# A change to a kernel

A Trainium2 kernel in raw Bass. Each change is traced through the code before it is run; then its result is given, and at the end why.

## The inputs

From the reference program:

~~~python
kernel_name = 'mk_flamingo_gated_d1_seqx_r4_f5b802'
~~~

The reference program's inputs, by name, type and shape:

~~~text
x: float32 [4, 512, 512]
ctx_512: float32 [4, 512, 128]
g_xattn: float32 [1]
g_ffn: float32 [1]
L0_xattn_Wq: float32 [128, 128]
L0_xattn_Wk: float32 [128, 128]
L0_xattn_gamma_raw: float32 []
L0_ffn_gate_w: float32 [8, 512]
L0_ffn_w1: float32 [8, 1024, 512]
L0_ffn_w2: float32 [8, 512, 1024]
L0_ffn_w3: float32 [8, 1024, 512]
~~~

## The kernel

This version passes the check below. Parts that the changes do not touch are left out, as marked.

~~~python
from contextlib import ExitStack
import concourse.bass as bass
from concourse import mybir
F32 = mybir.dt.float32
F32R = mybir.dt.float32r
BF16 = mybir.dt.bfloat16
I8 = mybir.dt.int8
I32 = mybir.dt.int32
U32 = mybir.dt.uint32
ALU = mybir.AluOpType
ACT = mybir.ActivationFunctionType
AX = mybir.AxisListType
P = 128
B, N, D = 4, 512, 512
TOKENS = B * N
TB = N // P
TILES = B * TB
HALF = TILES // 2
KTH = int(N * 0.3)
SIM_SCALE = 1.0 / (32.0 ** 0.5 * 4.0)
EPS = 1e-5
XBUFS = 3
EARLY = 2
E, I = 8, 1024
DC = D // P
IC = I // P
COLS = 512
REGION = TOKENS + P
META = D
ROW = D + E + 1
GROUPS, OPS, OPW = 3, 4, 1024
SEARCH = 4
ON_VECTOR = 2
WINDOW = 8
AIM = KTH - (WINDOW + 1) / 2
ON_POOL = 10
BIG = 3.0e38
W2_BY_ACT = 2
MOST_BLOCKS = 2 * TOKENS // P + E
def build(nc, x, ctxT, wqT, wkT, gateT, weights, gains, out):
    routed = nc.dram_tensor("routed", (E * REGION, ROW), F32).ap()
# ... lines 42 to 45 left out
    with stack:
        def sb(name, shape, dt=F32, on=stack):
            return on.enter_context(nc.sbuf_tensor(name, shape, dt))
        def sem(name):
            return stack.enter_context(nc.semaphore(name))
# ... lines 51 to 53 left out
        ident = sb("ident", [P, P])
# ... lines 55 to 64 left out
        part1 = ExitStack()
        S = sb("S", [P, TILES, N], F32, part1)
        work = sb("work", [P, 4096 + TB * ROW + 2 * D], F32, part1)
        xb_own = sb("xb_own", [P, XBUFS - 1, TB, D], F32, part1)
        rows_own = sb("rows_own", [P, TB, ROW], F32, part1)
# ... lines 70 to 87 left out
        act_sum = sb("act_sum", [P, TILES], F32, part1)
        is_low = sb("is_low", [P, HALF, 2], I32, part1)
        is_high = sb("is_high", [P, HALF, 2], I32, part1)
        in_window = sb("in_window", [P, TILES], I32, part1)
        span = sb("span", [P, HALF, 2], F32, part1)
        frac = sb("frac", [P, HALF], F32, part1)
# ... lines 94 to 99 left out
        settled = sb("settled", [P, 1], F32, part1)
        settled_i = sb("settled_i", [P, 1], I32, part1)
        max8 = sb("max8", [P, 8], F32, part1)
        ln_stats = sb("ln_stats", [P, TB, 6], F32, part1)
        ln_mv = sb("ln_mv", [P, 2, B, TB, 2], F32, part1)
        ln_v = sb("ln_v", [P, 2, B, TB], F32, part1)
        ln_r = sb("ln_r", [P, 2, B, TB], F32, part1)
        ln_m = sb("ln_m", [P, 2, B, TB], F32, part1)
        ln_s = sb("ln_s", [P, B, TB], F32, part1)
        ln_o = sb("ln_o", [P, 2, B, TB], F32, part1)
        score = sb("score", [P, TB, E], F32, part1)
        best = sb("best", [P, TB, 8], F32, part1)
        best_at = sb("best_at", [P, TB, 8], U32, part1)
        best_f = sb("best_f", [P, TB, 2], F32, part1)
        lead = sb("lead", [P, TB, 2], F32, part1)
        share = sb("share", [P, TB, 2], F32, part1)
        expert_no = sb("expert_no", [P, TB, 2, E], F32, part1)
        chosen = sb("chosen", [P, TB, 2, E], F32, part1)
        weighed = sb("weighed", [P, TB, 2, E], F32, part1)
        mask = sb("mask", [P, TB, E], BF16, part1)
        before = sb("before", [P, B + 1, E], BF16, part1)
        mask_sum = sb("mask_sum", [P, E], F32, part1)
        region_row = sb("region_row", [P, TB, E], F32, part1)
        place = sb("place", [P, TB, E], F32, part1)
        place_of = sb("place_of", [P, TB, 2, E], F32, part1)
        place_f = sb("place_f", [P, TB, 2], F32, part1)
        place_i = sb("place_i", [P, 2, TB, 2], I32, part1)
        token_no = sb("token_no", [P, TILES], I32, part1)
        blk_i = sb("blk_i", [P, E], I32, part1)
        blk_j = sb("blk_j", [P, E], I32, part1)
        blk_f = sb("blk_f", [P, E], F32, part1)
        blk_1 = sb("blk_1", [P, E], F32, part1)
        table_f = sb("table_f", [P, 5 * E], F32, part1)
        part1.close()
        xtile = sb("xtile", [P, ROW])
        xT_hi = sb("xT_hi", [P, DC, P], F32R)
        xT_lo = sb("xT_lo", [P, DC, P], F32R)
        hT_hi = sb("hT_hi", [P, 2, COLS], F32R)
        hT_lo = sb("hT_lo", [P, 2, COLS], F32R)
        act_g = sb("act_g", [P, 2, COLS])
        h = sb("h", [P, 2, COLS])
        y = sb("y", [P, D])
        w_hi.append(sb("w2_hi", [P, OPS, OPW], F32R))
        w_lo.append(sb("w2_lo", [P, OPS, OPW], F32R))
        ctx_sb = work[:, 0:2048].rearrange("p (b n) -> p b n", b=B)
        QT, KT = ([work[:, first + 512 * k:first + 512 * (k + 1)] for k in range(2)] for first in (3072, 4096))
        flags = [work[:, 3072 + 256 * k:3328 + 256 * k].bitcast(BF16) for k in range(ON_VECTOR)]
        signs = [work[:, 3840 + 128 * k:3968 + 128 * k].bitcast(I8) for k in range(2 * (HALF - ON_VECTOR))]
        masked = [work[:, N * k:N * (k + 1)] for k in range(ON_POOL + 4)]
        below = [raw[:, 2, TB * D + 128 * k:TB * D + 128 * (k + 1)].bitcast(I8) for k in range(TILES)]
        left_over = masked[0]
        A = [work[:, 2048 * k:2048 * (k + 1)].rearrange("p (i n) -> p i n", i=TB) for k in range(2)]
        rows = [rows_own, work[:, 4096:4096 + TB * ROW].rearrange("p (i n) -> p i n", i=TB)]
        xfT = [work[:, 4096 + TB * ROW + D * k:4096 + TB * ROW + D * (k + 1)] for k in range(2)]
        xb = [xb_own[:, k, :, :] for k in range(XBUFS - 1)] + [raw[:, 2, 0:TB * D].rearrange("p (i n) -> p i n", i=TB)]
        bank = [stack.enter_context(nc.psum_tensor(f"bank{k}", [P, COLS], F32)) for k in range(8)]
        GATE, UP, Y_BANK, X_BANK = (0, 2), (1, 3), 7, 6
        H_BANK = (4, 5)
        scores_ps = bank[6][:, 0:TB * E].rearrange("p (i e) -> p i e", e=E)
        rank_ps = bank[7][:, 0:TB * E].rearrange("p (i e) -> p i e", e=E)
        total_ps = bank[0][:, 0:E]
        settled_ps = bank[6][0:1, 64:65]
        wqk_in, gate_in, gain_in_s = sem("wqk_in"), sem("gate_in"), sem("gain_in_s")
        ctx_in = [sem(f"ctx_in{b}") for b in range(B)]
        x_in = [sem(f"x_in{k}") for k in range(XBUFS)]
        raw_in = [sem(f"raw_in{q}") for q in range(GROUPS)]
        raw_in_0 = [sem(f"raw_in_0_{q}") for q in range(GROUPS)]
        consts = sem("consts")
        qk_mm, qk_out, sim_mm, sim_out = sem("qk_mm"), sem("qk_out"), sem("sim_mm"), sem("sim_out")
        sim_moments, sd_set = sem("sim_moments"), sem("sd_set")
        probe_set = [sem("probe_set0"), sem("probe_set1")]
        act_counted = [sem("act_counted0"), sem("act_counted1")]
        probe_final, flagged, masked_own, masked_pool = sem("probe_final"), sem("flagged"), sem("masked_own"), sem("masked_pool")
        own_counted, all_counted = sem("own_counted"), sem("all_counted")
        settled_set, settled_mm, thr_set = sem("settled_set"), sem("settled_mm"), sem("thr_set")
        gains_act, gains_set = sem("gains_act"), sem("gains_set")
        ln1_stats, ln2_stats, base_set = sem("ln1_stats"), sem("ln2_stats"), sem("base_set")
        ln1_set, ln2_set, pads_in = sem("ln1_set"), sem("ln2_set"), sem("pads_in")
        sig_set, A_set, AA_mm, x1_set = sem("sig_set"), sem("A_set"), sem("AA_mm"), sem("x1_set")
        x1_stored = [sem(f"x1_stored{k}") for k in range(XBUFS)]
        rows_set, xfT_mm, xfT_out, scores_mm = sem("rows_set"), sem("xfT_mm"), sem("xfT_out"), sem("scores_mm")
        lead_set, share_set, mask_set, rank_mm = sem("lead_set"), sem("share_set"), sem("mask_set"), sem("rank_mm")
        place_set, routed_in, total_mm = sem("place_set"), [sem(f"routed_in{b}") for b in range(B)], sem("total_mm")
        table_set, pool_step = sem("table_set"), sem("pool_step")
        hi_set = [sem(f"hi_set{q}") for q in range(GROUPS)]
# ... lines 185 to 192 left out
        def entry(eng, row, e, least, most):
            return eng.value_load(table[0:1, bass.ds(e + row * E, 1)], min_val=least, max_val=most)
        def blocks(eng, e):
            first = entry(eng, 0, e, 0, MOST_BLOCKS - 1)
            end = entry(eng, 1, e, 1, MOST_BLOCKS)
            return eng.Fori(first, end)
        block = stack.enter_context(nc.Block())
        @block.sync
        def _(sp):
            sp.dma_start(wq[:, :], wqT).then_inc(wqk_in, 16)
            sp.dma_start(wk[:, :], wkT).then_inc(wqk_in, 16)
            for b in range(B):
                sp.dma_start(ctx_sb[:, b, :], ctxT[:, b, :]).then_inc(ctx_in[b], 16)
            for b in range(XBUFS):
                sp.dma_start(xb[b][:, :, :], x_tiles[b]).then_inc(x_in[b], 16)
            sp.dma_start(gate_w[:, :, :], gateT).then_inc(gate_in, 16)
            for q in range(2):
                sp.dma_start(raw[:, q, :], w_groups[0, q]).then_inc(raw_in_0[q], 16)
            for b in range(B):
                k = b % XBUFS
                sp.wait_ge(x1_set, TB * (b + 1))
                sp.dma_start(out_tiles[b], xb[k][:, :, :]).then_inc(x1_stored[k], 16)
                if b + XBUFS < B:
                    sp.wait_ge(x1_stored[k], 16)
                    sp.wait_ge(rows_set, b + 1)
                    sp.dma_start(xb[k][:, :, :], x_tiles[b + XBUFS]).then_inc(x_in[k], 16)
            sp.wait_ge(x1_stored[XBUFS - 1], 16)
            sp.wait_ge(routed_in[XBUFS - 1], 16 * 2 * TB)
            sp.dma_start(raw[:, 2, :], w_groups[0, 2]).then_inc(raw_in_0[2], 16)
            sp.wait_ge(table_set, 1)
            with sp.Fori(0, E) as e:
                at = entry(sp, 4, e, 0, E * REGION - P)
                sp.dma_start(routed[bass.ds(at, P), :], pad[:, :]).then_inc(pads_in, 16)
                sp.wait_ge(pads_in, e * 16 + 16)
                for b in range(B):
                    sp.wait_ge(routed_in[b], 16 * 2 * TB)
                first = entry(sp, 0, e, 0, MOST_BLOCKS - 1)
                some = entry(sp, 3, e, 1, REGION // P)
                with sp.Fori(0, some) as j:
                    sp.wait_ge(xtile_free, first + j + 1)
                    sp.dma_start(xtile[:, :], routed[bass.ds(e * REGION + j * P, P), :]).then_inc(xtile_in, 16)
            end = sp.value_load(table[0:1, 2 * E - 1:2 * E], min_val=1, max_val=MOST_BLOCKS)
            sp.wait_ge(xtile_free, end + 1)
            sp.dma_start(xtile[:, :], routed[0:P, :]).then_inc(xtile_in, 16)
        @block.gpsimd
        def _(pool):
            nc.gpsimd.memset(half_pow[:, :], 0.5)
            nc.gpsimd.memset(rsqrt_pow[:, :], -0.5)
            nc.gpsimd.memset(ident[:, :], 0.0)
            nc.gpsimd.memset(no_shift[:, :], 0)
            nc.gpsimd.memset(upper[:, :], 1.0)
# ... lines 244 to 246 left out
            nc.gpsimd.memset(before[:, 0, :], 0.0)
            nc.gpsimd.iota(rank8[:, :, :], [[0, TILES], [1, 8]], 1, 0, allow_small_or_imprecise_dtypes=True)
            nc.gpsimd.iota(expert_no[:, :, :, :], [[0, 2 * TB], [1, E]], 0, 0, allow_small_or_imprecise_dtypes=True)
            nc.gpsimd.iota(region_row[:, :, :], [[0, TB], [REGION, E]], 0, 0, allow_small_or_imprecise_dtypes=True)
            nc.gpsimd.iota(token_no[:, :], [[P, TILES]], 0, 1)
            pool.drain()
            nc.gpsimd.affine_select(out=ident[:, :], in_=ident[:, :], compare_op=ALU.not_equal, fill=1.0,
                                    base=0, pattern=[[-1, P]], channel_multiplier=1)
            nc.gpsimd.affine_select(out=upper[:, :], in_=upper[:, :], compare_op=ALU.is_gt, fill=0.0,
                                    base=0, pattern=[[1, P]], channel_multiplier=-1)
            nc.gpsimd.iota(pad[:, ROW - 1:ROW].bitcast(I32), [[0, 1]], TOKENS, 1)
            pool.drain()
            nc.gpsimd.memset(small[:, 0:1], 0.0).then_inc(consts, 1)
            pool.wait_ge(consts, 1)
            pool.dma_start(out[TOKENS:TOKENS + P, :], pad[:, 0:D]).then_inc(y_added, 16)
            for half in range(2):
                ts = slice(half * HALF, (half + 1) * HALF)
                pool.wait_ge(sim_moments, half + 1)
                nc.gpsimd.tensor_tensor(sim_sd[:, ts], sim_mv[:, ts, 1], half_pow[:, ts], ALU.pow).then_inc(sd_set, 1)
            steps = [0]
            def then(instruction):
                steps[0] += 1
                instruction.then_inc(pool_step, 1)
                pool.wait_ge(pool_step, steps[0])
            def scales(k, b, stats, done):
                pool.wait_ge(stats, b + 1)
                then(nc.gpsimd.tensor_scalar(ln_v[:, k, b, :], ln_mv[:, k, b, :, 1], EPS, 1.0, ALU.add, ALU.mult))
                then(nc.gpsimd.tensor_tensor(ln_r[:, k, b, :], ln_v[:, k, b, :], rsqrt_pow[:, :], ALU.pow))
                then(nc.gpsimd.tensor_tensor(ln_m[:, k, b, :], ln_r[:, k, b, :], ln_mv[:, k, b, :, 0], ALU.mult))
                if k == 0:
                    nc.gpsimd.tensor_scalar(ln_s[:, b, :], ln_r[:, k, b, :], c1, 1.0, ALU.mult, ALU.add)
                nc.gpsimd.tensor_scalar(ln_o[:, k, b, :], ln_m[:, k, b, :], neg_c1 if k == 0 else -1.0, 1.0,
                                        ALU.mult, ALU.mult).then_inc(done, 1)
            def route(b):
                pool.wait_ge(place_set, b + 1)
                for i in range(TB):
                    for k in range(2):
                        nc.gpsimd.indirect_dma_start(
                            routed, bass.IndirectOffsetOnAxis(ap=place_i[:, b % 2, i, k:k + 1], axis=0),
                            rows[b % 2][:, i, :], None, bounds_check=E * REGION - 1, oob_is_err=True,
                        ).then_inc(routed_in[b], 16)
            pool.wait_ge(gains_set, 1)
            for b in range(EARLY):
                scales(0, b, ln1_stats, ln1_set)
                pool.drain()
                for i in range(TB):
                    nc.gpsimd.tensor_scalar(xb[b][:, i, :], xb[b][:, i, :], ln_s[:, b, i:i + 1],
                                            ln_o[:, 0, b, i:i + 1], ALU.mult, ALU.add).then_inc(base_set, 1)
            for n in range(ON_POOL):
                pool.wait_ge(flagged, n + 1)
                nc.gpsimd.tensor_tensor(masked[n], masked[n], S[:, TILES - ON_POOL + n, :], ALU.add).then_inc(masked_pool, 1)
            for q in range(2):
                for j in range(OPS):
                    pool.wait_ge(hi_set[q], j + 1)
                    nc.gpsimd.tensor_tensor(w_lo[q][:, j, :], raw[:, q, j * OPW:(j + 1) * OPW], w_hi[q][:, j, :].bitcast(F32),
                                            ALU.subtract).then_inc(lo_set[q], 1)
            scales(0, 2, ln1_stats, ln1_set)
            scales(1, 0, ln2_stats, ln2_set)
            scales(1, 1, ln2_stats, ln2_set)
            for b in range(B):
                route(b)
                if b == 0:
                    scales(0, 3, ln1_stats, ln1_set)
                if b + 2 < B:
# ... lines 311 to 313 left out
            pool.wait_ge(y_added, 16)
            for k in range(XBUFS):
                pool.wait_ge(x1_stored[k], 16 * len(range(k, B, XBUFS)))
            def add_blocks(e):
                with blocks(pool, e) as g:
                    pool.wait_ge(y_set, g + 1)
                    nc.gpsimd.tensor_tensor(y_row[:, :], token_out[:, :], no_shift[:, :], ALU.add)
                    pool.drain()
                    nc.gpsimd.indirect_dma_start(
                        out, bass.IndirectOffsetOnAxis(ap=y_row[:, 0:1], axis=0), y[:, :], None,
                        bounds_check=TOKENS + P - 1, oob_is_err=True, compute_op=ALU.add,
                    ).then_inc(y_added, 16)
            def split_w2(e):
                pool.wait_ge(raw_in[2], e * 16 + 16)
                nc.gpsimd.tensor_tensor(arrived[:, :], no_shift[:, :], no_shift[:, :], ALU.add)
                for j in range(OPS):
                    if j >= W2_BY_ACT:
                        nc.gpsimd.tensor_scalar(w_hi[2][:, j, :], raw[:, 2, j * OPW:(j + 1) * OPW], 1.0, 1.0, ALU.mult, ALU.mult).then_inc(hi_set[2], 1)
                    pool.wait_ge(hi_set[2], e * OPS + OPS + j + 1)
                    nc.gpsimd.tensor_tensor(w_lo[2][:, j, :], raw[:, 2, j * OPW:(j + 1) * OPW], w_hi[2][:, j, :].bitcast(F32),
                                            ALU.subtract).then_inc(lo_set[2], 1)
            with pool.Fori(0, E - 1) as e:
                for q in range(GROUPS):
                    pool.wait_ge(lo_set[q], OPS * e + OPS)
                    pool.dma_start(raw[:, q, :], w_groups[bass.ds(e + 1, 1), q, :, :].squeeze(0)).then_inc(raw_in[q], 16)
                add_blocks(e)
                split_w2(e)
            add_blocks(E - 1)
            end = pool.value_load(table[0:1, 2 * E - 1:2 * E], min_val=1, max_val=MOST_BLOCKS)
            pool.wait_ge(y_added, end * 16 + 16)
        @block.tensor
        def _(pe):
            pe.wait_ge(wqk_in, 32)
            def project(b):
                pe.wait_ge(ctx_in[b], 16)
                nc.tensor.matmul(bank[4 + b % 2 * 2][:, :], wq[:, :], ctx_sb[:, b, :], start=True, stop=True)
                nc.tensor.matmul(bank[5 + b % 2 * 2][:, :], wk[:, :], ctx_sb[:, b, :], start=True, stop=True).then_inc(qk_mm, 1)
            project(0)
            project(1)
            for b in range(B):
                pe.wait_ge(qk_out, b + 1)
                for i in range(TB):
                    if b > 0:
                        pe.wait_ge(sim_out, TB * (b - 1) + i + 1)
                    nc.tensor.matmul(bank[i][:, :], QT[b % 2][:, i * P:(i + 1) * P], KT[b % 2], start=True, stop=True).then_inc(sim_mm, 1)
                if b + 2 < B:
                    project(b + 2)
            pe.wait_ge(settled_set, 1)
            pe.wait_ge(consts, 1)
            nc.tensor.matmul(settled_ps, ones_f[:, :], settled[:, :], start=True, stop=True).then_inc(settled_mm, 1)
            def add_transposed(b, tiles):
                At = A[b % 2]
                pe.wait_ge(A_set, b + 1)
                for i in tiles:
                    if b > 0:
                        pe.wait_ge(x1_set, TB * (b - 1) + i + 1)
                    nc.tensor.matmul(bank[i][:, :], ident[:, :], At[:, i, :], start=True, stop=False)
                    for j in range(TB):
                        last = nc.tensor.matmul(bank[i][:, j * P:(j + 1) * P], At[:, j, i * P:(i + 1) * P],
                                                ident[:, :], start=False, stop=(j == TB - 1))
                    last.then_inc(AA_mm, 1)
            def scores(b):
                pe.wait_ge(rows_set, b + 1)
                if b == 0:
                    pe.wait_ge(gate_in, 16)
                def transpose_tile(i):
                    if TB * b + i >= 2:
                        pe.wait_ge(xfT_out, TB * b + i - 1)
                    for c in range(DC):
                        last = nc.tensor.transpose(bank[4 + i % 2][:, c * P:(c + 1) * P], rows[b % 2][:, i, c * P:(c + 1) * P], ident[:, :])
                    last.then_inc(xfT_mm, 1)
                transpose_tile(0)
                for i in range(TB):
                    if i + 1 < TB:
                        transpose_tile(i + 1)
                    pe.wait_ge(xfT_out, TB * b + i + 1)
                    for c in range(DC):
                        last = nc.tensor.matmul(scores_ps[:, i, :], xfT[i % 2][:, c * P:(c + 1) * P], gate_w[:, c, :],
                                                start=(c == 0), stop=(c == DC - 1))
                    last.then_inc(scores_mm, 1)
            def ranks(b):
                pe.wait_ge(mask_set, b + 1)
                for i in range(TB):
                    nc.tensor.matmul(rank_ps[:, i, :], upper[:, :], mask[:, i, :], start=True, stop=False)
                    for j in range(i):
                        nc.tensor.matmul(rank_ps[:, i, :], ones_b[:, :], mask[:, j, :], start=False, stop=False)
                    last = nc.tensor.matmul(rank_ps[:, i, :], ones_b[:, :], before[:, b, :], start=False, stop=True)
                last.then_inc(rank_mm, 1)
            add_transposed(0, range(TB))
            add_transposed(1, range(TB))
            scores(0)
            for b in range(1, B):
                if b + 1 < B:
                    add_transposed(b + 1, range(TB // 2))
# ... lines 408 to 411 left out
            ranks(B - 1)
            nc.tensor.matmul(total_ps, ones_b[:, :], before[:, B, :], start=True, stop=True).then_inc(total_mm, 1)
            def three(out_ap, hi, lo, hi_w, lo_w, start, stop):
                nc.tensor.matmul(out_ap, hi, hi_w, start=start, stop=False)
                nc.tensor.matmul(out_ap, lo, hi_w, start=False, stop=False)
                return nc.tensor.matmul(out_ap, hi, lo_w, start=False, stop=stop)
            def transpose_x(n):
                pe.wait_ge(xtile_in, n * 16)
                for c in range(DC):
                    last = nc.tensor.transpose(bank[X_BANK][:, c * P:(c + 1) * P], xtile[:, c * P:(c + 1) * P], ident[:, :])
                last.then_inc(xT_mm, 1)
            def first_layer(s, which, c):
                into = (GATE if which == 0 else UP)[s]
                cols = slice(which * COLS, (which + 1) * COLS)
                last = three(bank[into][:, :], xT_hi[:, c, :], xT_lo[:, c, :], w_hi[s][:, c, cols], w_lo[s][:, c, cols],
                             c == 0, c == DC - 1)
                if c == DC - 1:
                    last.then_inc((gate_mm if which == 0 else up_mm)[s], 1)
            def transpose_h(s):
                for c in range(DC):
                    last = nc.tensor.transpose(bank[H_BANK[s]][:, c * P:(c + 1) * P], h[:, s, c * P:(c + 1) * P], ident[:, :])
                last.then_inc(hT_mm[s], 1)
            def second_layer(chunks):
                for k in chunks:
                    s, cols = k // DC, slice(k % DC * P, (k % DC + 1) * P)
                    w_cols = slice(k % 2 * COLS, (k % 2 + 1) * COLS)
                    last = three(bank[Y_BANK][:, :], hT_hi[:, s, cols], hT_lo[:, s, cols], w_hi[2][:, k // 2, w_cols],
                                 w_lo[2][:, k // 2, w_cols], k == 0, k == IC - 1)
                return last
# ... lines 441 to 478 left out
        def _(act):
# ... lines 480 to 485 left out
            def projected(b):
                act.wait_ge(qk_mm, b + 1)
                if b >= 2:
                    act.wait_ge(sim_mm, TB * (b - 1))
                nc.scalar.activation(QT[b % 2], bank[4 + b % 2 * 2][:, :], ACT.Copy)
                nc.scalar.activation(KT[b % 2], bank[5 + b % 2 * 2][:, :], ACT.Copy).then_inc(qk_out, 1)
            projected(0)
            projected(1)
            for b in range(B):
                for i in range(TB):
                    act.wait_ge(sim_mm, b * TB + i + 1)
                    nc.scalar.activation(S[:, b * TB + i, :], bank[i][:, :], ACT.Copy).then_inc(sim_out, 1)
                if b + 2 < B:
                    projected(b + 2)
            with act.Fori(0, SEARCH) as k:
                for half in range(2):
                    act.wait_ge(probe_set[half], k + 1)
                    for n in range(ON_VECTOR, HALF):
                        t = half * HALF + n
                        last = nc.scalar.activation(signs[half * (HALF - ON_VECTOR) + n - ON_VECTOR], S[:, t, :], ACT.Sign, bias=probe[:, t, 0:1], scale=-1.0,
                                                    accum_out=act_sum[:, t:t + 1])
                    last.then_inc(act_counted[half], 1)
            act.wait_ge(probe_final, 1)
            def count_masked(t, at, turn):
                return nc.scalar.activation(below[turn], at, ACT.Sign,
                                            bias=small[:, 6:7], scale=1.0, accum_out=act_sum[:, t:t + 1])
            def split_high(q, steps):
                for j in steps:
                    nc.scalar.activation(w_hi[q][:, j, :], raw[:, q, j * OPW:(j + 1) * OPW], ACT.Copy).then_inc(hi_set[q], 1)
            turn = 0
            act.wait_ge(raw_in_0[0], 16)
            for n in range(max(ON_POOL, TILES - ON_POOL)):
                if n < TILES - ON_POOL:
                    act.wait_ge(masked_own, n + 1)
                    last = count_masked(n, masked[ON_POOL + n % 4], turn).then_inc(own_counted, 1)
                    turn += 1
                if n < ON_POOL:
                    act.wait_ge(masked_pool, n + 1)
                    last = count_masked(TILES - ON_POOL + n, masked[n], turn)
                    turn += 1
                if n < OPS:
                    split_high(0, [n])
            last.then_inc(all_counted, 1)
            def sigmoids(b):
                if b >= 2:
                    act.wait_ge(AA_mm, TB * (b - 1))
                act.wait_ge(thr_set, 1)
                nc.scalar.activation(A[b % 2], S[:, b * TB:(b + 1) * TB, :], ACT.Sigmoid, scale=SIM_SCALE).then_inc(sig_set, 1)
            def xfT_copies(b):
                for i in range(TB):
                    act.wait_ge(xfT_mm, TB * b + i + 1)
                    if TB * b + i >= 2:
                        act.wait_ge(scores_mm, TB * b + i - 1)
                    nc.scalar.activation(xfT[i % 2], bank[4 + i % 2][:, :], ACT.Copy).then_inc(xfT_out, 1)
            def normal_rows(b):
                act.wait_ge(ln2_set, b + 1)
                if b >= 2:
                    act.wait_ge(routed_in[b - 2], 16 * 2 * TB)
                for i in range(TB):
                    last = nc.scalar.activation(rows[b % 2][:, i, 0:D], xb[b % XBUFS][:, i, :], ACT.Identity,
                                                bias=ln_o[:, 1, b, i:i + 1], scale=ln_r[:, 1, b, i:i + 1])
                last.then_inc(rows_set, 1)
            def late_base(b):
                act.wait_ge(ln1_set, b + 1)
                for i in range(TB):
                    nc.scalar.activation(xb[b % XBUFS][:, i, :], xb[b % XBUFS][:, i, :], ACT.Identity,
                                         bias=ln_o[:, 0, b, i:i + 1], scale=ln_s[:, b, i:i + 1]).then_inc(base_set, 1)
            def shares(b):
                act.wait_ge(lead_set, b + 1)
                nc.scalar.activation(share[:, :, :], lead[:, :, :], ACT.Sigmoid).then_inc(share_set, 1)
            sigmoids(0)
            sigmoids(1)
            act.wait_ge(raw_in_0[1], 16)
            split_high(1, range(OPS))
            sigmoids(2)
            normal_rows(0)
            xfT_copies(0)
            late_base(2)
            for b in range(1, B):
                if b + 2 < B:
                    sigmoids(b + 2)
                shares(b - 1)
                normal_rows(b)
                xfT_copies(b)
                if b == 1:
                    late_base(3)
            shares(B - 1)
            nc.scalar.preload_act_table(ACT.Silu)
            act.wait_ge(total_mm, 1)
            act.wait_ge(raw_in_0[2], 16)
            split_high(2, range(OPS))
            def x_high(n):
                act.wait_ge(xT_mm, n)
                nc.scalar.activation(xT_hi[:, :, :], bank[X_BANK][:, :].rearrange("p (c n) -> p c n", c=DC), ACT.Copy).then_inc(xhi_set, 1)
            def silu(s, nth):
                act.wait_ge(gate_mm[s], nth)
                nc.scalar.activation(act_g[:, s, :], bank[GATE[s]][:, :], ACT.Silu).then_inc(silu_set[s], 1)
            def h_high(s, nth):
                act.wait_ge(hT_mm[s], nth)
                nc.scalar.activation(hT_hi[:, s, :], bank[H_BANK[s]][:, :], ACT.Copy).then_inc(hhi_set[s], 1)
            act.wait_ge(table_set, 1)
            x_high(1)
            with act.Fori(0, E) as e:
                change = entry(act, 2, e, 0, 1 << 20)
                arrived = act.snap(e * 16 + 16)
                with blocks(act, e) as g:
                    nth = act.snap(g + 1)
                    silu(0, nth)
                    silu(1, nth)
                    h_high(0, nth)
                    x_high(nth + 1)
                    h_high(1, nth)
                    with act.If(g == change):
                        act.wait_ge(up_mm[0], nth)
# ... lines 600 to 611 left out
        def _(dve):
            V = nc.vector
            def stats(k, b, done):
                for i in range(TB):
                    V.bn_stats(ln_stats[:, i, :], xb[b % XBUFS][:, i, :])
                dve.drain()
                for i in range(TB):
                    last = V.bn_aggr(ln_mv[:, k, b, i, :], ln_stats[:, i, :])
                last.then_inc(done, 1)
                dve.drain()
            def x_stats(b):
                dve.wait_ge(x_in[b % XBUFS], 16 * (b // XBUFS + 1))
                stats(0, b, ln1_stats)
            V.memset(low[:, :, 1], 360.0)
            V.memset(high[:, :, 1], 20.0)
            def first_probes(half):
                ts = slice(half * HALF, (half + 1) * HALF)
                dve.wait_ge(sd_set, half + 1)
                V.scalar_tensor_tensor(probe[:, ts, 0], sim_sd[:, ts], 0.5, sim_mv[:, ts, 0], ALU.mult, ALU.add).then_inc(probe_set[half], 1)
                V.scalar_tensor_tensor(low[:, ts, 0], sim_sd[:, ts], -0.66, sim_mv[:, ts, 0], ALU.mult, ALU.add)
                V.scalar_tensor_tensor(high[:, ts, 0], sim_sd[:, ts], 1.54, sim_mv[:, ts, 0], ALU.mult, ALU.add)
            for b in range(B):
# ... lines 634 to 636 left out
                if b % 2 == 1:
                    dve.drain()
                    for t in range(TB * (b - 1), TB * (b + 1)):
                        last = V.bn_aggr(sim_mv[:, t, :], sim_stats[:, t // TB, t % TB, :])
                    last.then_inc(sim_moments, 1)
                if b == 1:
                    x_stats(0)
# ... lines 644 to 652 left out
            dve.drain()
            V.tensor_scalar(neg_c1, c1, -1.0, None, ALU.mult).then_inc(gains_set, 1)
            with dve.Fori(0, SEARCH) as k:
                for half in range(2):
# ... lines 657 to 692 left out
            def flag(place, t):
                return V.tensor_scalar(masked[place], S[:, t, :], probe[:, t, 0:1], -BIG, ALU.is_ge, ALU.mult)
            def add_own(t):
                V.tensor_tensor(masked[ON_POOL + t % 4], masked[ON_POOL + t % 4], S[:, t, :], ALU.add).then_inc(masked_own, 1)
            def top_pool(n):
                dve.wait_ge(masked_pool, n + 1)
                V.max(top8[:, own + n, :], masked[n])
# ... lines 700 to 722 left out
            dve.drain()
            V.tensor_reduce(settled[:, :], pick[:, :, :], AX.XY, ALU.add).then_inc(settled_set, 1)
            dve.drain()
            V.tensor_tensor(pick[:, :, :], pick[:, :, :], top8[:, :, :], ALU.mult)
# ... lines 727 to 732 left out
            with dve.If(rows_settled < TOKENS):
                with dve.Fori(0, TILES) as t:
# ... lines 735 to 743 left out
                    r = (KTH - 1) % 8
                    V.tensor_copy(thr[:, bass.ds(t, 1)], max8[:, r:r + 1])
                    dve.drain()
            with dve.Else():
# ... lines 748 to 750 left out
            def mask_A(b):
                dve.wait_ge(sig_set, b + 1)
                for i in range(TB):
                    t = b * TB + i
                    last = V.scalar_tensor_tensor(A[b % 2][:, i, :], S[:, t, :], thr[:, t:t + 1], A[b % 2][:, i, :],
                                                  ALU.is_ge, ALU.mult)
                last.then_inc(A_set, 1)
            def x1(b):
                for i in range(TB):
                    dve.wait_ge(AA_mm, TB * b + i + 1)
                    dve.wait_ge(base_set, TB * b + i + 1)
                    V.scalar_tensor_tensor(xb[b % XBUFS][:, i, :], bank[i][:, :], c2, xb[b % XBUFS][:, i, :],
                                           ALU.mult, ALU.add).then_inc(x1_set, 1)
                dve.drain()
                stats(1, b, ln2_stats)
            def choose(b):
                dve.wait_ge(scores_mm, TB * (b + 1))
                V.tensor_copy(score[:, :, :], scores_ps)
                dve.drain()
                for i in range(TB):
                    V.max(best[:, i, :], score[:, i, :])
                dve.drain()
                for i in range(TB):
                    V.max_index(best_at[:, i, :], best[:, i, :], score[:, i, :])
                V.tensor_tensor(lead[:, :, 0], best[:, :, 0], best[:, :, 1], ALU.subtract)
                V.tensor_tensor(lead[:, :, 1], best[:, :, 1], best[:, :, 0], ALU.subtract).then_inc(lead_set, 1)
                dve.drain()
                V.tensor_copy(best_f[:, :, :], best_at[:, :, 0:2])
                dve.drain()
                V.tensor_tensor(chosen[:, :, :, :], expert_no[:, :, :, :], best_f[:, :, :].unsqueeze(3).to_broadcast([P, TB, 2, E]), ALU.is_equal)
                dve.drain()
                V.tensor_tensor(mask[:, :, :], chosen[:, :, 0, :], chosen[:, :, 1, :], ALU.add)
                V.tensor_reduce(mask_sum[:, :], chosen[:, :, :, :].rearrange("p i k e -> p e (i k)"), AX.X, ALU.add)
                dve.drain()
                V.tensor_tensor(before[:, b + 1, :], before[:, b, :], mask_sum[:, :], ALU.add).then_inc(mask_set, 1)
                dve.wait_ge(share_set, b + 1)
                V.tensor_scalar(share[:, :, :], share[:, :, :], tanh_f, None, ALU.mult)
                dve.drain()
                V.tensor_tensor(weighed[:, :, :, :], chosen[:, :, :, :], share[:, :, :].unsqueeze(3).to_broadcast([P, TB, 2, E]), ALU.mult)
                dve.drain()
                V.tensor_tensor(rows[b % 2][:, :, META:META + E], weighed[:, :, 0, :], weighed[:, :, 1, :], ALU.add)
                V.tensor_copy(rows[b % 2][:, :, ROW - 1].bitcast(I32), token_no[:, b * TB:(b + 1) * TB])
                dve.wait_ge(rank_mm, b + 1)
                V.tensor_tensor(place[:, :, :], rank_ps, region_row[:, :, :], ALU.add)
                dve.drain()
                V.tensor_tensor(place_of[:, :, :, :], chosen[:, :, :, :], place[:, :, :].unsqueeze(2).to_broadcast([P, TB, 2, E]), ALU.mult)
                dve.drain()
                V.tensor_reduce(place_f[:, :, :], place_of[:, :, :, :], AX.X, ALU.add)
                dve.drain()
                V.tensor_copy(place_i[:, b % 2, :, :], place_f[:, :, :]).then_inc(place_set, 1)
            def split_low(q, n, steps):
                for j in steps:
                    dve.wait_ge(hi_set[q], (n - 1) * OPS + j + 1)
                    V.tensor_tensor(w_lo[q][:, j, :], raw[:, q, j * OPW:(j + 1) * OPW], w_hi[q][:, j, :].bitcast(F32),
                                    ALU.subtract).then_inc(lo_set[q], 1)
            mask_A(0)
            mask_A(1)
            x_stats(2)
            x1(0)
            mask_A(2)
            x1(1)
            choose(0)
            x_stats(3)
            mask_A(3)
            for b in range(2, B):
                x1(b)
                choose(b - 1)
            choose(B - 1)
            dve.wait_ge(total_mm, 1)
            V.tensor_tensor(table_f[:, 4 * E:5 * E], total_ps, region_row[:, 0, :], ALU.add)
            V.tensor_scalar(blk_f[:, :], total_ps, float(P - 1), None, ALU.add)
            dve.drain()
            V.tensor_copy(blk_i[:, :], blk_f[:, :])
            dve.drain()
# ... lines 825 to 828 left out
            dve.drain()
            V.tensor_scalar(table_f[:, 3 * E:4 * E], blk_f[:, :], 1.0, None, ALU.max)
            dve.drain()
            V.tensor_tensor_scan(table_f[:, E:2 * E], blk_1[:, :], table_f[:, 3 * E:4 * E], 0.0, ALU.mult, ALU.add)
            dve.drain()
            V.tensor_tensor(table_f[:, 0:E], table_f[:, E:2 * E], table_f[:, 3 * E:4 * E], ALU.subtract)
            V.tensor_scalar(table_f[:, 2 * E:3 * E], table_f[:, E:2 * E], -1.0, None, ALU.add)
            dve.drain()
            V.memset(table_f[:, 3 * E - 1:3 * E], float(1 << 16))
# ... lines 838 to 842 left out
            def x_low(n):
                dve.wait_ge(xhi_set, n)
                V.tensor_copy(meta_next[:, :], xtile[:, META:META + E])
                V.tensor_copy(token_next[:, :], xtile[:, ROW - 1:ROW].bitcast(I32)).then_inc(xtile_free, 1)
                V.tensor_tensor(xT_lo[:, :, :], bank[X_BANK][:, :].rearrange("p (c n) -> p c n", c=DC), xT_hi[:, :, :].bitcast(F32),
                                ALU.subtract).then_inc(xT_set, 1)
            def take_meta():
                dve.drain()
                V.tensor_copy(meta_now[:, :], meta_next[:, :])
                V.tensor_copy(token_now[:, :], token_next[:, :])
                dve.drain()
            def product(s, nth):
                dve.wait_ge(silu_set[s], nth)
                dve.wait_ge(up_mm[s], nth)
                V.tensor_tensor(h[:, s, :], bank[UP[s]][:, :], act_g[:, s, :], ALU.mult).then_inc(h_set[s], 1)
            def h_low(s, nth):
                dve.wait_ge(hhi_set[s], nth)
                V.tensor_tensor(hT_lo[:, s, :], bank[H_BANK[s]][:, :], hT_hi[:, s, :].bitcast(F32), ALU.subtract).then_inc(hT_set[s], 1)
            x_low(1)
            take_meta()
            split_low(2, 1, range(OPS))
            with dve.Fori(0, E) as e:
                change = entry(dve, 2, e, 0, 1 << 20)
                after = dve.snap(e + 2)
                with blocks(dve, e) as g:
# ... lines 868 to 878 left out
                    dve.wait_ge(y_added, g * 16 + 16)
                    V.tensor_scalar(y[:, :], bank[Y_BANK][:, :], meta_now[:, bass.ds(e, 1)], None, ALU.mult).then_inc(y_out, 1)
                    V.tensor_copy(token_out[:, :], token_now[:, :]).then_inc(y_set, 1)
                    take_meta()
# ... lines 883 to 888 left out
def kernel(x, ctx_512, g_xattn, g_ffn, L0_xattn_Wq, L0_xattn_Wk, L0_xattn_gamma_raw, L0_ffn_gate_w,
# ... lines 890 to 893 left out
    def plain(a):
        return np.ascontiguousarray(np.asarray(a))
# ... lines 896 to 908 left out
    aps = [nc.dram_tensor(k, a.shape, mybir.dt.from_np(a.dtype), kind="ExternalInput").ap() for k, a in arrays.items()]
    out = nc.dram_tensor("out", (TOKENS + P, D), F32, kind="ExternalOutput").ap()
# ... lines 911 to 914 left out
~~~

## The check

Each version is built for the chip and then run in the instruction-level simulator with its race detector on. The run must end, and the outputs must be finite and agree with the reference within bounds. A version can fail by a data race, a semaphore race, a deadlock, NaN or inf, wrong values, a read of memory that it has not written, or a refusal by the build. The simulator fills memory that was never written with NaN and refuses most reads of bytes that still belong to an earlier tile.

## Change 1, to the kernel above

~~~diff
--- before.py
+++ after.py
@@ -123,7 +123,7 @@
         place = sb("place", [P, TB, E], F32, part1)
         place_of = sb("place_of", [P, TB, 2, E], F32, part1)
         place_f = sb("place_f", [P, TB, 2], F32, part1)
-        place_i = sb("place_i", [P, 2, TB, 2], I32, part1)
+        place_i = sb("place_i", [P, B, TB, 2], I32, part1)
         token_no = sb("token_no", [P, TILES], I32, part1)
         blk_i = sb("blk_i", [P, E], I32, part1)
         blk_j = sb("blk_j", [P, E], I32, part1)
@@ -149,7 +149,9 @@
         below = [raw[:, 2, TB * D + 128 * k:TB * D + 128 * (k + 1)].bitcast(I8) for k in range(TILES)]
         left_over = masked[0]
         A = [work[:, 2048 * k:2048 * (k + 1)].rearrange("p (i n) -> p i n", i=TB) for k in range(2)]
-        rows = [rows_own, work[:, 4096:4096 + TB * ROW].rearrange("p (i n) -> p i n", i=TB)]
+        S_flat = S[:, :, :].rearrange("p t n -> p (t n)")
+        rows = [rows_own] + [part[:, at:at + TB * ROW].rearrange("p (i n) -> p i n", i=TB)
+                             for part, at in ((work, 4096), (S_flat, 0), (S_flat, TB * ROW))]
         xfT = [work[:, 4096 + TB * ROW + D * k:4096 + TB * ROW + D * (k + 1)] for k in range(2)]
         xb = [xb_own[:, k, :, :] for k in range(XBUFS - 1)] + [raw[:, 2, 0:TB * D].rearrange("p (i n) -> p i n", i=TB)]
         bank = [stack.enter_context(nc.psum_tensor(f"bank{k}", [P, COLS], F32)) for k in range(8)]
@@ -282,8 +284,8 @@
                 for i in range(TB):
                     for k in range(2):
                         nc.gpsimd.indirect_dma_start(
-                            routed, bass.IndirectOffsetOnAxis(ap=place_i[:, b % 2, i, k:k + 1], axis=0),
-                            rows[b % 2][:, i, :], None, bounds_check=E * REGION - 1, oob_is_err=True,
+                            routed, bass.IndirectOffsetOnAxis(ap=place_i[:, b, i, k:k + 1], axis=0),
+                            rows[b][:, i, :], None, bounds_check=E * REGION - 1, oob_is_err=True,
                         ).then_inc(routed_in[b], 16)
             pool.wait_ge(gains_set, 1)
             for b in range(EARLY):
@@ -380,7 +382,7 @@
                     if TB * b + i >= 2:
                         pe.wait_ge(xfT_out, TB * b + i - 1)
                     for c in range(DC):
-                        last = nc.tensor.transpose(bank[4 + i % 2][:, c * P:(c + 1) * P], rows[b % 2][:, i, c * P:(c + 1) * P], ident[:, :])
+                        last = nc.tensor.transpose(bank[4 + i % 2][:, c * P:(c + 1) * P], rows[b][:, i, c * P:(c + 1) * P], ident[:, :])
                     last.then_inc(xfT_mm, 1)
                 transpose_tile(0)
                 for i in range(TB):
@@ -540,9 +542,9 @@
             def normal_rows(b):
                 act.wait_ge(ln2_set, b + 1)
                 if b >= 2:
-                    act.wait_ge(routed_in[b - 2], 16 * 2 * TB)
-                for i in range(TB):
-                    last = nc.scalar.activation(rows[b % 2][:, i, 0:D], xb[b % XBUFS][:, i, :], ACT.Identity,
+                    act.wait_ge(A_set, b)
+                for i in range(TB):
+                    last = nc.scalar.activation(rows[b][:, i, 0:D], xb[b % XBUFS][:, i, :], ACT.Identity,
                                                 bias=ln_o[:, 1, b, i:i + 1], scale=ln_r[:, 1, b, i:i + 1])
                 last.then_inc(rows_set, 1)
             def late_base(b):
@@ -560,7 +562,6 @@
             sigmoids(2)
             normal_rows(0)
             xfT_copies(0)
-            late_base(2)
             for b in range(1, B):
                 if b + 2 < B:
                     sigmoids(b + 2)
@@ -568,10 +569,12 @@
                 normal_rows(b)
                 xfT_copies(b)
                 if b == 1:
+                    late_base(2)
                     late_base(3)
             shares(B - 1)
             nc.scalar.preload_act_table(ACT.Silu)
             act.wait_ge(total_mm, 1)
+            act.wait_ge(routed_in[1], 16 * 2 * TB)
             act.wait_ge(raw_in_0[2], 16)
             split_high(2, range(OPS))
             def x_high(n):
@@ -788,8 +791,8 @@
                 dve.drain()
                 V.tensor_tensor(weighed[:, :, :, :], chosen[:, :, :, :], share[:, :, :].unsqueeze(3).to_broadcast([P, TB, 2, E]), ALU.mult)
                 dve.drain()
-                V.tensor_tensor(rows[b % 2][:, :, META:META + E], weighed[:, :, 0, :], weighed[:, :, 1, :], ALU.add)
-                V.tensor_copy(rows[b % 2][:, :, ROW - 1].bitcast(I32), token_no[:, b * TB:(b + 1) * TB])
+                V.tensor_tensor(rows[b][:, :, META:META + E], weighed[:, :, 0, :], weighed[:, :, 1, :], ALU.add)
+                V.tensor_copy(rows[b][:, :, ROW - 1].bitcast(I32), token_no[:, b * TB:(b + 1) * TB])
                 dve.wait_ge(rank_mm, b + 1)
                 V.tensor_tensor(place[:, :, :], rank_ps, region_row[:, :, :], ALU.add)
                 dve.drain()
@@ -797,7 +800,7 @@
                 dve.drain()
                 V.tensor_reduce(place_f[:, :, :], place_of[:, :, :, :], AX.X, ALU.add)
                 dve.drain()
-                V.tensor_copy(place_i[:, b % 2, :, :], place_f[:, :, :]).then_inc(place_set, 1)
+                V.tensor_copy(place_i[:, b, :, :], place_f[:, :, :]).then_inc(place_set, 1)
             def split_low(q, n, steps):
                 for j in steps:
                     dve.wait_ge(hi_set[q], (n - 1) * OPS + j + 1)
~~~

### Trace

1. The diff, hunk by hunk.
- `place_i` grows from `[P, 2, TB, 2]` to `[P, B, TB, 2]` I32: 64 to 128 bytes per partition.
- `rows` goes from two buffers to four; `rows[2]` and `rows[3]` are cut from `S_flat` at 0 and at `TB * ROW`.
- `route`, the transposes in `scores`, and `choose` index `rows[b]` and `place_i[:, b]`.
- `normal_rows(b)` for b >= 2 waits `A_set >= b` instead of `routed_in[b - 2] >= 128`.
- `late_base(2)` moves on the scalar queue to after `xfT_copies(1)`, directly before `late_base(3)`.
- The scalar queue gains `wait_ge(routed_in[1], 128)` before `split_high(2, ...)`.

2. Ranges. ROW = 512 + 8 + 1 = 521 and TB * ROW = 2084. S holds 16 * 512 = 8192 floats. `rows[2]` covers floats 0..2083: tiles 0-3 and 36 columns of tile 4. `rows[3]` covers 2084..4167: the rest of tile 4, tiles 5-7 and 72 columns of tile 8. Both fit in S, do not overlap, and are plain fp32 views at 4-byte addresses. `rows[1]` is still work 4096..6179, directly below `xfT`.

3. Does `normal_rows(2)` overwrite S that is still to be read? The tiles hit are 0-4. Their late readers are `sigmoids(0)` and `sigmoids(1)` on the scalar queue, whose `sig_set` the mask steps wait for, and `mask_A(0)` and `mask_A(1)` on the vector queue. `A_set >= 2` covers those two, because the increment sits on the last instruction of each and the PSUM page of the Trainium skill gives ScalarE and VectorE strict FIFO queues with increments firing at completion. Also, `ln2_set >= 3` comes from `x1(2)`, which the vector queue issues after `mask_A(3)`. Two waits close it.

4. Does `rows[3]` clobber tile 8, which belongs to batch 2? `mask_A(2)` reads S tiles 8-11. `normal_rows(3)` waits `A_set >= 3`, which is the end of `mask_A(2)`; `mask_A(2)` waited `sig_set` 3, so the read of `sigmoids(2)` is covered too. The 72-column spill is covered by the index b rather than b - 1.

5. Older S readers. Pool's `masked[n]` adds read S, but the scalar queue waited `masked_pool` up to 10 before the sigmoids. The threshold search and its `If` on the vector queue precede `mask_A(0)`. The vector queue waited `act_counted` for the scalar Sign passes before `mask_A(0)`, so `A_set` covers them.

6. The vector writes into `rows[b]` columns 512..520. `choose(2)` and `choose(3)` follow `mask_A(3)` in the vector stream. The last word, 2084 + 3*521 + 520 = 4167, is in tile 8, read last by `mask_A(2)`. `sigmoids(2)`'s read finished before `sig_set >= 3`, which `mask_A(2)` waited. Every word of a routed row is written: 0..511 by `normal_rows`, 512..519 by the add, 520 by the token copy. `route(b)` waits `place_set >= b + 1`; that follows `scores_mm`, hence `rows_set`. No NaN word is sent.

7. What did the removed `routed_in[b - 2]` wait protect? `rows[b % 2]` and, through the chain, `place_i[:, b % 2]`. Each batch now has its own buffer of both kinds, so neither is reused within the four batches. The reads `rows[b]`, `place_i[:, b, i, k:k + 1]` and the writers agree on index b for b = 0..3.

8. Can the moved `late_base(2)` deadlock? Scalar order is `sigmoids(2)`, `normal_rows(0)`, `xfT_copies(0)`, `sigmoids(3)`, `shares(0)`, `normal_rows(1)`, `xfT_copies(1)`, `late_base(2)`, `late_base(3)`. The vector queue runs `x1(0)`, `mask_A(2)`, `x1(1)`, `choose(0)`, `x_stats(3)`, `mask_A(3)`, and only then `x1(2)`, the first to need `base_set >= 9`. `sigmoids(3)` needs `AA_mm >= 8`; `shares(0)` needs `lead_set` 1; `normal_rows(1)` needs `ln2_set` 2, which pool gives before `route(0)`. None needs `x1(2)`.

9. PE's side: `xfT_copies(1)` needs `scores(1)`. Before it, the printed `add_transposed(2, range(2))` waits `A_set` 3 and `x1_set` 5 and 6, all from `x1(1)`. Lines 408-411 are left out, so their order is not judged; the remaining tiles 2 and 3 of batch 2 would wait `x1_set` 7 and 8, also from `x1(1)`. The functions printed show no need for `x1_set` 9 at that point.

10. `late_base(3)` waits `ln1_set >= 4`, given by pool after `route(0)`. That needs `choose(0)`, hence `share_set` 1 and `rank_mm` 1; `shares(0)` is already behind. `x_stats(3)` needs the reload of `xb[0]`, gated by `rows_set >= 1` and a store, both earlier. No cycle forms.

11. `base_set` values: pool adds 8, then the scalar queue 9..12 and 13..16. `late_base(2)` still waits `ln1_set >= 3`, issued by pool after its base work, so the counts cannot mix. `xb[2]` meanwhile is read only by `x_stats(2)`, finished before `ln1_stats` 3.

12. Memory after `part1.close()`. In floats from the start of S, ignoring padding: xtile 0..520, xT_hi to 1032, xT_lo to 1544, hT_hi to 2568, hT_lo to 3592, act_g to 4616, h to 5640, y to 6152, w2_hi to 10248, w2_lo to 14344. The new rows lie under xtile through act_g. Could a scatter still be reading them? The sync queue waits all four `routed_in[b] >= 128` before the first load of `xtile`. xT_hi follows `xtile_in` via `xT_mm`; xT_lo, hT and act_g follow that. The DMA page of the Trainium skill says a full count means the data has landed, and 8 scatters times 16 is exactly 128.

13. w2_hi over S 6153..8191 and work 0..2056 misses both new rows buffers; it hits tiles 12-15, A[0] and the start of A[1], whose users precede `total_mm`. w2_lo reaches work 2057..6152 and hits the rest of A[1] and `rows[1]`. The scalar queue used to know `routed_in[1]` from `normal_rows(3)`; the added wait restores it. The vector `split_low(2, 1, ...)` additionally follows `x_low(1)`, which lies behind every `routed_in`.

14. The reload of `raw[:, 2, :]` overwrites `xb[2]`. It waits `x1_stored[2]` and `routed_in[2]`; the latter implies `rows_set` 3, so `normal_rows(2)` has read `xb[2]`. Unchanged and still sound.

15. Space: growth is 64 bytes per partition; the total cannot be formed with allocations left out. The new operands are SBUF fp32 or int32 for engines that already took such views.

16. Weighing: no fault was found. The riskiest new access is `normal_rows(3)` writing into S tile 8, closed by `act.wait_ge(A_set, b)` with b = 3; next is the later reuse under xtile and hT, closed by the sync queue's four `routed_in` waits. The forecast is that the version passes, with residual doubt in the left-out lines.

Verdict before the run: it passes the check (chance of passing: 90 in 100).

### Result

The version passed the check.

## Why change 1 passed

A near version failed with a data race:

~~~text
RaceCondition: Single-core race (core 0)
WRITE(place_i) without proper synchronization with prior op READ(place_i) that updates routed_in0 to 16, but this WRITE only waited on routed_in0 >= 0.
Prior Instruction I-301 :  PL DMACopy out=[dt.float32@routed_set:[[521, 17408], [1, 521]]] in=[dt.float32@rows_own_set:[[2084, 128], [1, 521]], dt.int32@place_i_set:[[16, 128], [1, 1]], R[Pool_val_17407_299]] queue=qPoolDynamic mode=Copy oob_is_err=True cce_op=AluOpType.bypass single_packet=False ant_dge_precooked=False  update:S[routed_in0]+=16
[cut]
~~~

From that version to this one:

~~~diff
--- before.py
+++ after.py
@@ -124,5 +124,5 @@
         place_of = sb("place_of", [P, TB, 2, E], F32, part1)
         place_f = sb("place_f", [P, TB, 2], F32, part1)
-        place_i = sb("place_i", [P, 2, TB, 2], I32, part1)
+        place_i = sb("place_i", [P, B, TB, 2], I32, part1)
         token_no = sb("token_no", [P, TILES], I32, part1)
         blk_i = sb("blk_i", [P, E], I32, part1)
@@ -285,5 +285,5 @@
                     for k in range(2):
                         nc.gpsimd.indirect_dma_start(
-                            routed, bass.IndirectOffsetOnAxis(ap=place_i[:, b % 2, i, k:k + 1], axis=0),
+                            routed, bass.IndirectOffsetOnAxis(ap=place_i[:, b, i, k:k + 1], axis=0),
                             rows[b][:, i, :], None, bounds_check=E * REGION - 1, oob_is_err=True,
                         ).then_inc(routed_in[b], 16)
@@ -801,5 +801,5 @@
                 V.tensor_reduce(place_f[:, :, :], place_of[:, :, :, :], AX.X, ALU.add)
                 dve.drain()
-                V.tensor_copy(place_i[:, b % 2, :, :], place_f[:, :, :]).then_inc(place_set, 1)
+                V.tensor_copy(place_i[:, b, :, :], place_f[:, :, :]).then_inc(place_set, 1)
             def split_low(q, n, steps):
                 for j in steps:
~~~

Change 1 removes `act.wait_ge(routed_in[b - 2], 16 * 2 * TB)` from `normal_rows`. In the passing kernel that wait did two jobs. It kept `rows[b % 2]` until the scatters of batch b - 2 had landed. Through `rows_set`, the PE's `scores(b)` and `scores_mm`, it also held back the `place_i` write in `choose(b)`.

The near version had four `rows` buffers but still wrote `place_i[:, b % 2, :, :]`. Its message names a WRITE of `place_i` against I-301, a DMA that reads `rows_own_set` and `place_i_set` and adds 16 to `routed_in0`. The write had waited only for `routed_in0 >= 0`. The message does not name the writer; it is likely the `V.tensor_copy` of `choose(2)`, back in slot 0. The printed `[16, 128]` pattern is the two-slot tensor: 2 * 4 * 2 = 16 elements.

The passing version differs only in `place_i = sb("place_i", [P, B, TB, 2], I32, part1)` and in index b at the scatter and at the copy. Each slot is written once, so no later write meets a pending offset read. The rule is the message's: a compute instruction's write over a DMA's source needs that DMA's completion, and the Trainium skill's DMA page counts only the full increment as landed. The new `rows` buffers in S are covered by `act.wait_ge(A_set, b)`.

On a chip. No chip run of this version is shown, and a pass in the simulator leaves that open.

The trace in hindsight. Step 7 decided it: it named both buffers that the removed wait protected and matched index b at writer and reader. Steps 3 and 4 closed the reuse of S, and steps 12 and 13 the reuse after `part1.close()`.

Step 9 is false in one phrase: "waits `A_set` 3 and `x1_set` 5 and 6, all from `x1(1)`". `A_set` 3 comes from `mask_A(2)`; only the `x1_set` counts come from `x1(1)`. No deadlock follows.

Step 9 and the rank part of step 10 rested on left-out PE lines, and step 3's `ln2_set` 3 on left-out Pool lines. Step 12's map ignored padding. The pass settles that the moved `late_base(2)` does not hang this version in the simulator, and that its space suffices.

To carry over. When a wait on a DMA's completion is removed because its data buffer gets more slots, check that every other buffer the same DMA reads, its offset table included, gets as many slots or keeps a wait of its own.
